# A change to a kernel

A Trainium2 kernel in raw Bass. Each change is traced through the code before it is run; then its result is given, and at the end why.

## The inputs

From the reference program:

~~~python
kernel_name = 'mk_macaron_d1_jaxref_r8_14dc1d'
~~~

The reference program's inputs, by name, type and shape:

~~~text
L0_attn_x: float32 [8, 256, 128]
L0_attn_WQ: float32 [128, 128]
L0_attn_bQ: float32 [128]
L0_attn_WK: float32 [128, 128]
L0_attn_bK: float32 [128]
L0_attn_WV: float32 [128, 128]
L0_attn_bV: float32 [128]
L0_attn_WO: float32 [8, 128]
L0_attn_bO: float32 [128]
L0_ffn_W_exp: float32 [128, 512]
L0_ffn_b_exp: float32 [512]
L0_ffn_up_weights: float32 [9, 256, 2, 2]
L0_ffn_up_bias: float32 [512]
L0_ffn_down_weights: float32 [9, 256, 2, 2]
L0_ffn_W_con: float32 [512, 128]
L0_ffn_b_con: float32 [128]
L0_ffn_down_bias: float32 [128]
~~~

## The kernel

This version passes the check below. Parts that the changes do not touch are left out, as marked.

~~~python
import concourse.bass as bass
from concourse import mybir
from contextlib import ExitStack
F32 = mybir.dt.float32
BF16 = mybir.dt.bfloat16
ALU = mybir.AluOpType
ACT = mybir.ActivationFunctionType
AX = mybir.AxisListType
B, S, D, H = 8, 256, 128, 16
DH = D // H
HID = 4 * D
C = HID // D
STAGES = HID.bit_length() - 1
EPS = 1e-5
SCALE = float(DH) ** -0.5
MASKED = -1e30
HH = H // 2
HP = HH // 2
J = S // 64
UNITS = 2 * B
PARTS = 3
ROWS = PARTS * PARTS * DH
VW = 32
MAX_AT = {3: 0, 0: 256, 2: 320}
EXP_AT = {3: 0, 0: 64, 1: 320}
def build(nc, x, WQ, bQ, WK, bK, WV, bV, WO, bO, W_exp, b_exp, up_w, up_b, down_w, W_con, b_con, down_b, out):
    ctx = ExitStack()
    with ctx:
        def sb(name, shape, dt=F32):
            return ctx.enter_context(nc.sbuf_tensor(name, shape, dt))
        def sem(name):
            return ctx.enter_context(nc.semaphore(name))
        X = sb("X", [128, B, 2, D])
        HT = sb("HT", [128, B, C, S])
        XNT = sb("XNT", [128, B, S])
        XN = sb("XN", [128, 2, 2, D])
        XN2T = sb("XN2T", [128, S])
        YS = sb("YS", [128, S])
        ST1 = sb("ST1", [128, 2 * B, 6])
        ST = sb("ST", [128, 2, 6])
        VE = sb("VE", [128, 2])
        MV1 = sb("MV1", [128, B, 2, 2])
        RS1 = sb("RS1", [128, B, 2])
        MV = sb("MV", [128, 2, 2])
        RS = sb("RS", [128, 2])
        POW = sb("POW", [128, B * 2])
        WUP = sb("WUP", [128, 2, HID])
        WDT = sb("WDT", [128, 2, HID])
        TM = sb("TM", [128, 2, HID])
        WDN = sb("WDN", [128, C, D])
        BW = sb("BW", [128, STAGES, 1024])
        PR = BW[:, :, :].rearrange("p s n -> p (s n)").bitcast(BF16)[:, 0:B * 2 * PARTS * S]\
# ... lines 53 to 56 left out
        WQP = sb("WQP", [128, D])
        WKP = sb("WKP", [128, D])
        WOs = sb("WOs", [DH + 1, D])
        BV = sb("BV", [128, D])
        BVP = sb("BVP", [128, D // 2])
        ROW = sb("ROW", [C, 2, D])
        RTM = sb("RTM", [C, 2, D])
        RW = sb("RW", [C, STAGES - 2, 256])
        RCOL = sb("RCOL", [8, D])
        COL = sb("COL", [128, 12])
        CW = sb("CW", [128, 2, 2, 4])
        CT = sb("CT", [128, 3, C])
        BUP = sb("BUP", [128, C])
        BQS = sb("BQS", [128, 1])
        BY = sb("BY", [128, 2])
        IDF = sb("IDF", [128, 128])
        IDB = sb("IDB", [128, 128], BF16)
        TRI = sb("TRI", [128, 2, 128])
        MSK = sb("MSK", [128, 2, 4, 64], BF16)
        QKF = sb("QKF", [128, 2, 2, S])
        RES = sb("RES", [128, 2, 2, S])
        QS = sb("QS", [128, 4, HH, S], BF16)
        KS = sb("KS", [128, 4, HH, S], BF16)
        VA = sb("VA", [128, B, 2 * D])
        OWN = sb("OWN", [128, 2])
        VS = sb("VS", [128, 2, H // 2, J, VW])
        PX = HT[:, 0:5, :, :].rearrange("p b c t -> p (b c t)")\
            .rearrange("p (g k n) -> p g k n", g=2, k=5)
        ONES = sb("ONES", [128, 2], BF16)
        PM = sb("PM", [128, 2, 5, 8])
        NM = sb("NM", [128, HP, J])
        NR = sb("NR", [128, HP * J])
        MP = sb("MP", [128, 8, HP * J], BF16)
        ZC = sb("ZC", [128, HP * J])
        EPSC = sb("EPSC", [128, 2])
        HOLD = sb("HOLD", [128, 1])
        HOLDP = sb("HOLDP", [128, 1])
        MT = sb("MT", [PARTS * HP * J, 128], BF16)
        OT = sb("OT", [128, S])
        RD = sb("RD", [128, 2 * HH])
        ZH = sb("ZH", [128, 2, DH, H])
        Z = sb("Z", [128, 2, DH])
        ZT = sb("ZT", [DH + 1, S])
        P = [ctx.enter_context(nc.psum_tensor(f"P{i}", [128, 512], F32)) for i in range(8)]
        scr_q = nc.dram_tensor("scr_q", [B, ROWS + PARTS, H, S], BF16).ap()
        scr_k = nc.dram_tensor("scr_k", [B, PARTS * DH, H, S], BF16).ap()
# ... lines 103 to 117 left out
        ve3_ready = sem("ve3_ready")
# ... lines 119 to 136 left out
        xn1_ready = sem("xn1_ready")
        t1_done = sem("t1_done")
        xnt1_ready = sem("xnt1_ready")
        up1_done = [sem(f"up1_done{c}") for c in range(C)]
        gelu1_done = [sem(f"gelu1_done{c}") for c in range(C)]
        down1_done = sem("down1_done")
        ys1_ready = sem("ys1_ready")
# ... lines 144 to 148 left out
        xn2_ready = sem("xn2_ready")
        t2_done = sem("t2_done")
        xn2t_ready = sem("xn2t_ready")
# ... lines 152 to 171 left out
        mts_ready = sem("mts_ready")
        m_in = [sem(f"m_in{u}") for u in range(4)]
        s2_done = [sem(f"s2_done{k}") for k in range(5)]
        exp_done = [sem(f"exp_done{k}") for k in range(5)]
        pv_done = sem("pv_done")
        ot_ready = sem("ot_ready")
        ott_done = sem("ott_done")
        rd_ready = sem("rd_ready")
        zh_ready = sem("zh_ready")
# ... lines 181 to 184 left out
        x2_done = sem("x2_done")
        st3 = sem("st3")
        mv3_ready = sem("mv3_ready")
        rs3_ready = sem("rs3_ready")
        xn3_ready = sem("xn3_ready")
        t3_done = sem("t3_done")
        xnt3_ready = sem("xnt3_ready")
        up3_done = [sem(f"up3_done{c}") for c in range(C)]
        gelu3_done = [sem(f"gelu3_done{c}") for c in range(C)]
        down3_done = sem("down3_done")
        ys3_ready = sem("ys3_ready")
        yt3_done = sem("yt3_done")
        out_ready = sem("out_ready")
        out_sent = sem("out_sent")
        CONSTS = 6
        up_flat = up_w.rearrange("s k a c -> s (k a c)")
        down_flat = down_w.rearrange("s k a c -> s (k a c)")
        FIRST, LAST = -2, UNITS + 2
        LOOP_FROM, ROUNDS = 5, 2
        def steps(eng, step):
            for s in range(FIRST, LOOP_FROM):
                step(s, s, 0)
            with eng.Fori(0, ROUNDS) as it:
                for s in range(LOOP_FROM, LOOP_FROM + 4):
                    step(s, it * 4 + s, it)
            for s in range(LOOP_FROM + 4 * ROUNDS, LAST + 1):
                step(s, s, 0)
        def batches(eng, step):
            step(0, 0)
            step(1, 1)
            with eng.Fori(0, B // 2 - 2) as it:
                step(it * 2 + 2, 2)
                step(it * 2 + 3, 3)
            step(B - 2, B - 2)
            step(B - 1, B - 1)
        def one(b):
            return bass.ds(b, 1)
        def xb(b):
            return X[:, one(b), :, :].rearrange("p o u d -> p (o u) d")
        def part(b, i):
            return PR[:, one(b), :, i, :].rearrange("p o q t -> p (o q) t")
        def bank(g, k):
            return (5 * g + k) % 2
        def head(par, hp):
            return HP * par + hp
# ... lines 230 to 232 left out
            def load_x(n):
                half = slice(n * B // 2, (n + 1) * B // 2)
                sp.dma_start(X[:, half, :, :].rearrange("p b u d -> p (b u) d"),
                             x[half].rearrange("b (u p) d -> p (b u) d", p=128)).then_inc(x_in[n], 16)
# ... lines 237 to 255 left out
            def load_unit(u, b, half):
                heads = slice(half * HH, (half + 1) * HH)
                sp.dma_start(QS[0:ROWS + PARTS, u, :, :].rearrange("p h t -> p (h t)"),
                             scr_q[one(b), :, heads, :].rearrange("o r h t -> (o r) (h t)"))\
                  .then_inc(stack_in[u], 16)
                src = scr_k[one(b), :, heads, :].rearrange("o r h t -> o r (h t)")
                sp.dma_start(KS[0:ROWS, u, :, :].rearrange("p h t -> p (h t)"),
                             src.to_broadcast([PARTS, PARTS * DH, HH * S])).then_inc(stack_in[u], 16)
# ... lines 264 to 279 left out
            def step(s, t, it):
                g = s + 3
                if 4 <= g < UNITS:
                    sp.wait_ge(s2_done[4], t)
                    load_unit(g % 4, 2 * it + g // 2, g % 2)
                g = s + 1
                if 0 <= g < UNITS:
                    sp.wait_ge(mts_ready, t + 2)
                    for par in range(2):
                        sp.dma_start(QS[ROWS:ROWS + PARTS, g % 4, HP * par:HP * (par + 1), :]
                                     .rearrange("i h t -> i (h t)"),
                                     MT[:, 64 * par:64 * par + 64]).then_inc(m_in[g % 4], 16)
# ... lines 292 to 298 left out
        def _(pool):
            chain = [0]
            def link(ins):
                chain[0] += 1
                ins.then_inc(pool_chain, 1)
                pool.wait_ge(pool_chain, chain[0])
# ... lines 305 to 319 left out
            for s in range(STAGES - 2):
                w = 2 ** s
                y = ROW[:, s % 2, :].rearrange("p (n a w) -> p n a w", a=2, w=w)
                W = RW[:, s, :].rearrange("p (n w a c) -> p n w a c", w=w, a=2, c=2)
# ... lines 324 to 332 left out
            def rstd1(n):
                half = slice(n * B // 2, (n + 1) * B // 2)
                pool.wait_ge(ln1_stats, n + 1)
                link(pool.tensor_scalar(MV1[:, half, :, 1], MV1[:, half, :, 1], EPS, None, ALU.add))
                link(pool.tensor_tensor(RS1[:, half, :].rearrange("p b u -> p (b u)"),
                                        MV1[:, half, :, 1].rearrange("p b u -> p (b u)"), POW[:, 0:B], ALU.pow))
            def xn1(b, n):
                if n >= 2:
                    pool.wait_ge(t1_done, b - 1)
                xn = XN[:, n % 2, :, :]
                pool.tensor_tensor(xn, xb(b), MV1[:, one(b), :, 0:1].rearrange("p o u c -> p (o u) c")
                                   .to_broadcast([128, 2, D]), ALU.subtract).then_inc(xc1_ready, 1)
                pool.wait_ge(xc1_ready, b + 1)
                pool.tensor_tensor(xn, xn, RS1[:, one(b), :].rearrange("p o u -> p (o u)").unsqueeze(2)
                                   .to_broadcast([128, 2, D]), ALU.mult).then_inc(xn1_ready, 1)
# ... lines 348 to 383 left out
            def rstd2(b):
                pool.wait_ge(mv2_ready, b + 1)
                pool.tensor_tensor(VE[:, :], MV[:, :, 1], EPSC[:, :], ALU.add).then_inc(ve2_ready, 1)
                pool.wait_ge(ve2_ready, b + 1)
                pool.tensor_tensor(RS[:, :], VE[:, :], POW[:, 0:2], ALU.pow).then_inc(rs2_ready, 1)
            def half2(b, n):
                if n + 2 < B:
                    rstd2(b + 2)
                pool.wait_ge(part1_done, b + 1)
                if n >= 2:
                    pool.wait_ge(part3_done, b - 1)
                pool.tensor_tensor(RES[:, n % 2, :, :], QKF[:, n % 2, :, :], part(b, 0), ALU.subtract)\
                    .then_inc(res_ready, 1)
            rstd2(0)
            rstd2(1)
            batches(pool, half2)
            def step(s, t, it):
                b = s // 2
                if s % 2 == 0 and 0 <= b < B:
                    if b >= 2:
                        pool.wait_ge(pv_done, t - 2)
                    pool.tensor_tensor(HOLDP[:, :], ZC[:, 0:1], ZC[:, 0:1], ALU.add)
                    n = H // 2 * J
                    pool.tensor_tensor(VS[:, b % 2, :, :, :].rearrange("p a j (c w) -> p (a j) c w", c=2)[:, :, :, 0:DH],
                                       VA[:, one(2 * it + b), :].rearrange("p o (n d) -> p (o n) d", d=DH)
                                       .unsqueeze(2).to_broadcast([128, n, 2, DH]),
                                       OWN[:, :].unsqueeze(1).unsqueeze(3).to_broadcast([128, n, 2, DH]),
                                       ALU.mult).then_inc(vs_ready, 1)
                g = s + 2
                if 0 <= g < UNITS:
                    nm = NM[:, :, :].rearrange("p a j -> p (a j)")
                    pool.wait_ge(nm_ready, t + 3)
                    if g >= 1:
                        pool.wait_ge(mt_done, t + 2)
                    pool.tensor_tensor(MP[:, 0, :], nm, ZC[:, :], ALU.add).then_inc(mp1, 1)
                    pool.wait_ge(mp1, t + 3)
                    pool.tensor_tensor(NR[:, :], nm, MP[:, 0, :], ALU.subtract).then_inc(mp2, 1)
                    pool.wait_ge(mp2, t + 3)
                    pool.tensor_tensor(MP[:, 1, :], NR[:, :], ZC[:, :], ALU.add).then_inc(mp3, 1)
                    pool.wait_ge(mp3, t + 3)
                    pool.tensor_tensor(MP[:, 2, :], NR[:, :], MP[:, 1, :], ALU.subtract).then_inc(mp_ready, 1)
            pool.wait_ge(vb_ready, B)
            pool.wait_ge(own_ready, 2)
            steps(pool, step)
            with pool.Fori(0, B) as b:
                pool.wait_ge(mv3_ready, b + 1)
                pool.tensor_tensor(VE[:, :], MV[:, :, 1], EPSC[:, :], ALU.add).then_inc(ve3_ready, 1)
                pool.wait_ge(ve3_ready, b + 1)
                pool.tensor_tensor(RS[:, :], VE[:, :], POW[:, 0:2], ALU.pow).then_inc(rs3_ready, 1)
        @block.scalar
        def _(act):
            act.dma_start(ROW[:, 0, :], b_exp.rearrange("(c n) -> c n", c=C)).then_inc(row_in, 16)
            act.dma_start(RW[:, :, :], up_flat[0:STAGES - 2].rearrange("s (c n) -> c s n", c=C))\
                .then_inc(row_in, 16)
            act.dma_start(WDN[:, :, :], W_con.rearrange("(c p) e -> p c e", p=128)).then_inc(wcon_in, 16)
            act.dma_start(RCOL[0:C, :], up_b.rearrange("(c n) -> c n", c=C)).then_inc(rcol_in, 16)
            for n, v in ((4, bQ), (5, bK)):
                act.dma_start(RCOL[n:n + 1, :].rearrange("o (d h) -> o d h", h=H),
                              v.rearrange("(o h d) -> o d h", o=1, h=H),
                               allow_slow_non_contiguous=True).then_inc(rcol_in, 16)
            for n, v in ((6, b_con), (7, down_b)):
                act.dma_start(RCOL[n:n + 1, :], v.rearrange("(o n) -> o n", o=1)).then_inc(rcol_in, 16)
# ... lines 446 to 452 left out
            act.wait_ge(wc_t, 1)
            act.activation(WDT[:, 0, :], P[7][:, :], ACT.Copy).then_inc(wdt_ready, 1)
            act.wait_ge(col_t, 1)
            act.activation(COL[:, 0:12], P[6][:, 0:12], ACT.Copy).then_inc(col_ready, 1)
            act.activation(IDB[:, :], IDF[:, :], ACT.Copy).then_inc(idb_ready, 1)
            act.wait_ge(tri_ready, 2)
            for par in range(2):
                rows = slice(64 * par, 64 * par + 64)
                for m in range(2):
                    act.activation(MSK[rows, m, :, :], TRI[rows, m, 64 * par:64 * par + 64].unsqueeze(1)
                                   .to_broadcast([64, 4, 64]), ACT.Copy).then_inc(msk_ready, 1)
            def gelu(b, c, up_done, gelu_done):
                act.wait_ge(up_done[c], b + 1)
                act.activation(HT[:, one(b), c, :].rearrange("p o t -> p (o t)"), P[1 + c][:, 0:S],
                               ACT.Gelu, bias=BUP[:, c:c + 1]).then_inc(gelu_done[c], 1)
            def xnt(b, t_done, ready):
                act.wait_ge(t_done, b + 1)
                act.activation(XNT[:, one(b), :].rearrange("p o t -> p (o t)"), P[0][:, 0:S], ACT.Copy)\
                   .then_inc(ready, 1)
            def ys(b, down_done, ready):
                act.wait_ge(down_done, b + 1)
                act.activation(YS[:, :], P[5][:, 0:S], ACT.Identity, bias=BY[:, 1:2], scale=0.5)\
                   .then_inc(ready, 1)
            xnt(0, t1_done, xnt1_ready)
            act.wait_ge(bias_ready, 3)
            xnt(1, t1_done, xnt1_ready)
            def gelus1(b, n):
                gelu(b, 0, up1_done, gelu1_done)
                gelu(b, 1, up1_done, gelu1_done)
                if n + 2 < B:
                    xnt(b + 2, t1_done, xnt1_ready)
                gelu(b, 2, up1_done, gelu1_done)
                gelu(b, 3, up1_done, gelu1_done)
            gelus1(0, 0)
            with act.Fori(1, B - 2) as b:
                gelus1(b, 1)
# ... lines 489 to 491 left out
            for dst, w in ((WQP, WQs), (WKP, WKs)):
                act.activation(dst[:, :].rearrange("k (d h) -> k d h", h=H),
                               w[:, :].rearrange("k (h d) -> k d h", h=H), ACT.Copy).then_inc(wqk_ready, 1)
            def ys1(b, first=False):
                if not first:
                    act.wait_ge(yt1_done, b)
                ys(b, down1_done, ys1_ready)
            def xn2t(b, first=False):
                if not first:
                    act.wait_ge(v_done, b)
                act.wait_ge(t2_done, b + 1)
                act.activation(XN2T[:, :], P[0][:, 0:S], ACT.Copy).then_inc(xn2t_ready, 1)
            def qk(b, n):
                if n >= 2:
                    act.wait_ge(res_ready, b - 1)
                if n == 0:
                    act.wait_ge(dn_stage, STAGES)
                act.wait_ge(qk_done, b + 1)
                for m, (bias, scale) in enumerate(((BQS[:, :], SCALE), (COL[:, 9:10], 1.0))):
                    for dst in (QKF[:, n % 2, m, :], part(b, 0)[:, m, :]):
                        ins = act.activation(dst, P[7][:, m * S:(m + 1) * S], ACT.Identity,
                                             bias=bias, scale=scale)
                ins.then_inc(part1_done, 1)
            def half2(b, n):
                xn2t(b, n == 0)
                if n + 2 < B:
                    ys1(b + 2)
                qk(b, n)
# ... lines 520 to 522 left out
            def exps(g, k, t):
                act.wait_ge(s2_done[k], t)
                act.activation(PX[:, g % 2, k, :], P[2 + bank(g, k)][:, :], ACT.Exp).then_inc(exp_done[k], 1)
            def step(s, t, it):
                def ex(k):
                    if 0 <= s < UNITS:
                        exps(s, k, t + 1)
                if 0 <= s < UNITS and s >= 2:
                    act.wait_ge(pv_done, t - 1)
                ex(0)
                g = s + 1
                if 0 <= g < UNITS:
                    act.wait_ge(mt_done, t + 2)
                    if g >= 1:
                        act.wait_ge(m_in[s % 4], (it + (s // 4 + 1)) * 32)
                    act.activation(MT[:, :], P[5][0:PARTS * HP * J, 0:64].bitcast(BF16), ACT.Copy)\
                       .then_inc(mts_ready, 1)
                ex(1)
                ex(2)
                ex(3)
                b = (s - 3) // 2
                if s % 2 and 0 <= b < B:
                    act.wait_ge(zt_done, 2 * it + (b + 1))
                    if b >= 1:
                        act.wait_ge(wo_done, 2 * it + b)
                    act.activation(ZT[0:DH, :], P[7][0:DH, 0:S], ACT.Copy).then_inc(zts_ready, 1)
                if 0 <= s - 1 < UNITS:
                    act.wait_ge(pv_done, t)
                    if s >= 2:
                        act.wait_ge(ott_done, t - 1)
                    act.activation(OT[:, :], P[4][:, 0:S], ACT.Copy).then_inc(ot_ready, 1)
                ex(4)
            steps(act, step)
            def ys3(b, first=False):
                if not first:
                    act.wait_ge(yt3_done, b)
                ys(b, down3_done, ys3_ready)
            def ffn2(b, n):
                gelu(b, 0, up3_done, gelu3_done)
                gelu(b, 1, up3_done, gelu3_done)
                if n + 2 < B:
                    xnt(b + 2, t3_done, xnt3_ready)
                gelu(b, 2, up3_done, gelu3_done)
                gelu(b, 3, up3_done, gelu3_done)
                if n >= 1:
                    ys3(b - 1, n == 1)
            xnt(0, t3_done, xnt3_ready)
            xnt(1, t3_done, xnt3_ready)
            batches(act, ffn2)
            ys3(B - 1)
        @block.vector
        def _(dve):
            chain = [0]
            def link(ins):
                chain[0] += 1
                ins.then_inc(dve_chain, 1)
                dve.wait_ge(dve_chain, chain[0])
            def stats1(half):
                dve.wait_ge(x_in[half], 16)
                tiles = range(half * B, half * B + B)
                for n in tiles:
                    ins = dve.bn_stats(ST1[:, n, :], X[:, n // 2, n % 2, :])
                link(ins)
                for n in tiles:
                    ins = dve.bn_aggr(MV1[:, n // 2, n % 2, :], ST1[:, n, :])
                ins.then_inc(ln1_stats, 1)
# ... lines 589 to 592 left out
            def stage(W, y, o, w, transposed, done):
                yv = y.rearrange("p (n a w) -> p n a w", a=2, w=w)
                Wv = W.rearrange("p (n w a c) -> p n w a c", w=w, a=2, c=2)
                for i in range(2):
                    wv = Wv[:, :, :, :, i].rearrange("p n w a -> p n a w") if not transposed else \
                        Wv[:, :, :, i, :].rearrange("p n w a -> p n a w")
                    ins = dve.tensor_tensor(TM[:, i, :].rearrange("p (n a w) -> p n a w", a=2, w=w), wv,
                                            yv[:, :, i:i + 1, :].to_broadcast([128, HID // (2 * w), 2, w]), ALU.mult)
                link(ins)
                ins = dve.tensor_tensor(o, TM[:, 0, :], TM[:, 1, :], ALU.add)
                done(ins)
# ... lines 604 to 606 left out
                def done(ins):
                    ins.then_inc(up_stage, 1)
                    dve.wait_ge(up_stage, s + 1)
# ... lines 610 to 614 left out
                def done(ins):
                    ins.then_inc(dn_stage, 1)
                    dve.wait_ge(dn_stage, n + 1)
# ... lines 618 to 621 left out
            def stats(b, st_done, mv_done):
                for u in range(2):
                    ins = dve.bn_stats(ST[:, u, :], X[:, one(b), u, :].rearrange("p o d -> p (o d)"))
                ins.then_inc(st_done, 1)
                dve.wait_ge(st_done, b + 1)
                dve.memset(HOLD[:, :], 0.0)
                for u in range(2):
                    ins = dve.bn_aggr(MV[:, u, :], ST[:, u, :])
                ins.then_inc(mv_done, 1)
            def normalise(b, n, rs_ready, left, ready):
                if n >= 2:
                    dve.wait_ge(left, b - 1)
                dve.wait_ge(rs_ready, b + 1)
                for u in range(2):
                    ins = dve.tensor_scalar(XN[:, n % 2, u, :], X[:, one(b), u, :].rearrange("p o d -> p (o d)"),
                                            MV[:, u, 0:1], RS[:, u:u + 1], ALU.subtract, ALU.mult)
                ins.then_inc(ready, 1)
            def x1_stats(b):
                dve.wait_ge(yt1_done, b + 1)
                dve.tensor_tensor(xb(b), xb(b), P[6][:, 0:S].rearrange("p (u d) -> p u d", u=2), ALU.add)\
                   .then_inc(x1_done, 1)
                dve.wait_ge(x1_done, b + 1)
                dve.memset(HOLD[:, :], 0.0)
                stats(b, st2, mv2_ready)
            def v_blocks(b):
                dve.wait_ge(v_done, b + 1)
                dve.tensor_tensor(VA[:, one(b), :].rearrange("p o (a j d) -> p (o a) j d", j=J, d=DH),
                                  P[1][:, 0:S].rearrange("p (j a d) -> p a j d", j=J, d=DH),
                                  BVP[:, :].rearrange("p (a d) -> p a d", d=DH).unsqueeze(2)
                                  .to_broadcast([128, H // 2, J, DH]), ALU.add).then_inc(vb_ready, 1)
            def parts(b, n):
                dve.wait_ge(res_ready, b + 1)
                dve.tensor_copy(part(b, 1), RES[:, n % 2, :, :]).then_inc(part2_done, 1)
                dve.wait_ge(part2_done, b + 1)
                dve.tensor_tensor(part(b, 2), RES[:, n % 2, :, :], part(b, 1), ALU.subtract)\
                   .then_inc(part3_done, 1)
# ... lines 658 to 663 left out
            def norm2(b, n):
                normalise(b, n, rs2_ready, t2_done, xn2_ready)
            def half2(b, n):
                v_blocks(b)
                if n + 2 < B:
                    x1_stats(b + 2)
                if n >= 1:
                    parts(b - 1, n - 1)
                if n + 2 < B:
                    norm2(b + 2, n + 2)
# ... lines 674 to 678 left out
            def maxima(g, k, t):
                dve.wait_ge(s1_done[k], t)
                dve.tensor_reduce(PM[:, g % 2, k, :], P[bank(g, k)][:, :].rearrange("p (n w) -> p n w", w=64),
                                  AX.X, ALU.max).then_inc(max_done[k], 1)
            def step(s, t, it):
                def mx(k):
                    if 0 <= s + 2 < UNITS:
                        maxima(s + 2, k, t + 3)
                mx(0)
                b = (s - 4) // 2
                if s % 2 == 0 and 0 <= b < B:
                    dve.wait_ge(wo_done, 2 * it + (b + 1))
                    x = xb(2 * it + b)
                    dve.tensor_tensor(x, x, P[7][:, S:2 * S].rearrange("p (u d) -> p u d", u=2), ALU.add)\
                       .then_inc(x2_done, 1)
                mx(1)
                mx(2)
                g = s - 2
                if 0 <= g < UNITS:
                    dve.wait_ge(ott_done, t - 1)
                    o = P[6][:, 0:2 * 128].rearrange("p (n w) -> p n w", w=VW // 2)
                    dve.reciprocal(RD[:, :], o[:, :, DH]).then_inc(rd_ready, 1)
                    dve.wait_ge(rd_ready, t - 1)
                    at = HH * (g % 2)
                    dve.tensor_tensor(ZH[:, :, :, at:at + HH].rearrange("p u d h -> p u h d"),
                                      P[6][:, 0:2 * 128].rearrange("p (u h w) -> p u h w", u=2, w=VW // 2)[:, :, :, 0:DH],
                                      RD[:, :].rearrange("p (u h) -> p u h", u=2).unsqueeze(3)
                                      .to_broadcast([128, 2, HH, DH]), ALU.mult).then_inc(zh_ready, 1)
                    if g % 2:
                        dve.wait_ge(zh_ready, t - 1)
                        if g >= 2:
                            dve.wait_ge(zt_done, 2 * it + g // 2)
                        dve.tensor_reduce(Z[:, :, :].rearrange("p u d -> p (u d)"),
                                          ZH[:, :, :, :].rearrange("p u d h -> p (u d) h"),
                                          AX.X, ALU.add).then_inc(z_ready, 1)
                mx(3)
                mx(4)
                g = s + 2
                if 0 <= g < UNITS:
                    if g >= 1:
                        dve.wait_ge(mp2, t + 2)
                    dve.wait_ge(max_done[4], t + 3)
                    pm = PM[:, g % 2, :, :]
                    for j, of in ((3, pm[:, 0:HP, 0:4]), (0, pm[:, 0:HP, 4:5]), (2, pm[:, 0:HP, 5:8]),
                                  (1, pm[:, HP, :].rearrange("p (a j) -> p a j", j=2))):
                        ins = dve.tensor_reduce(NM[:, :, j], of, AX.X, ALU.max, negate=True)
                    ins.then_inc(nm_ready, 1)
            steps(dve, step)
            dve.wait_ge(x2_done, B)
            def ln3(b, n):
                stats(b, st3, mv3_ready)
                normalise(b, n, rs3_ready, t3_done, xn3_ready)
            def result(b):
                dve.wait_ge(yt3_done, b + 1)
                dve.tensor_tensor(xb(b), xb(b), P[6][:, 0:S].rearrange("p (u d) -> p u d", u=2), ALU.add)\
                   .then_inc(out_ready, 1)
            def ffn2(b, n):
                if n + 2 < B:
                    ln3(b + 2, n + 2)
                if n >= 2:
                    result(b - 2)
            ln3(0, 0)
            ln3(1, 1)
            batches(dve, ffn2)
            result(B - 2)
            result(B - 1)
        @block.tensor
        def _(pe):
            pe.wait_ge(id_ready, 1)
# ... lines 748 to 752 left out
            pe.wait_ge(row_folded, 1)
            pe.transpose(P[6][:, 0:C], ROW[:, (STAGES - 2) % 2, :], IDF[0:C, 0:C])
            pe.transpose(P[6][:, C:C + 8], RCOL[:, :], IDF[0:8, 0:8]).then_inc(col_t, 1)
            def t_x(b, ready, left, done, first=False, slot=0):
                pe.wait_ge(ready, b + 1)
                if not first:
                    pe.wait_ge(left, b)
                for u in range(2):
                    ins = pe.transpose(P[0][:, u * 128:(u + 1) * 128], XN[:, slot, u, :], IDF[:, :])
                ins.then_inc(done, 1)
            def up(b, c, ready, gelu_done, done, first=False):
                if c == 0:
                    pe.wait_ge(ready, b + 1)
                if not first:
                    pe.wait_ge(gelu_done[c], b)
                pe.matmul(P[1 + c][:, 0:S], WUP[:, STAGES % 2, c * 128:(c + 1) * 128],
                          XNT[:, one(b), :].rearrange("p o t -> p (o t)"), start=True, stop=True)\
                  .then_inc(done[c], 1)
            def down(b, gelu_done, ys_ready, done, first=False):
                if not first:
                    pe.wait_ge(ys_ready, b)
                for c in range(C):
                    pe.wait_ge(gelu_done[c], b + 1)
                    ins = pe.matmul(P[5][:, 0:S], WDN[:, c, :],
                                    HT[:, one(b), c, :].rearrange("p o t -> p (o t)"),
                                    start=c == 0, stop=c == C - 1)
                ins.then_inc(done, 1)
            def t_y(b, ys_ready, left, done, first=False):
                pe.wait_ge(ys_ready, b + 1)
                if not first:
                    pe.wait_ge(left, b)
                for u in range(2):
                    ins = pe.transpose(P[6][:, u * 128:(u + 1) * 128], YS[:, u * 128:(u + 1) * 128], IDF[:, :])
                ins.then_inc(done, 1)
            def up1(b, c, first=False):
                up(b, c, xnt1_ready, gelu1_done, up1_done, first)
            def t_x1(b, n):
                t_x(b, xn1_ready, xnt1_ready, t1_done, n == 0, n % 2)
            def half1(b, n):
                up1(b, 0, n == 0)
                up1(b, 1, n == 0)
                if n + 2 < B:
                    t_x1(b + 2, n + 2)
                up1(b, 2, n == 0)
                up1(b, 3, n == 0)
            t_x1(0, 0)
            t_x1(1, 1)
            pe.wait_ge(up_stage, STAGES)
            batches(pe, half1)
            pe.wait_ge(dn_stage, STAGES)
            for c in range(C):
                ins = pe.transpose(P[7][:, c * 128:(c + 1) * 128],
                                   WDT[:, STAGES % 2, c * 128:(c + 1) * 128], IDF[:, :])
            ins.then_inc(wdn_t, 1)
            pe.wait_ge(wdn_ready, 1)
            def t_x2(b, n):
                t_x(b, xn2_ready, xn2t_ready, t2_done, n == 0, n % 2)
            def qkv(b, first=False):
                pe.wait_ge(xn2t_ready, b + 1)
                if not first:
                    pe.wait_ge(part1_done, b)
                for n, w in enumerate((WQP, WKP)):
                    ins = pe.matmul(P[7][:, n * S:(n + 1) * S], w[:, :], XN2T[:, :], start=True, stop=True)
                ins.then_inc(qk_done, 1)
                if not first:
                    pe.wait_ge(vb_ready, b)
                for j in range(J):
                    for par in range(2):
                        w = WVs[:, :].rearrange("k (f c n) -> k f c n", f=2, c=2)[:, :, par, :]
                        ins = pe.matmul(P[1][64 * par:64 * par + 64, 64 * j:64 * j + 64],
                                        XN2T[:, 64 * j:64 * j + 64], w, start=True, stop=True)
                ins.then_inc(v_done, 1)
            pe.wait_ge(wqk_ready, 2)
            def down1(b, first=False):
                down(b, gelu1_done, ys1_ready, down1_done, first)
            def t_y1(b, first=False):
                t_y(b, ys1_ready, x1_done, yt1_done, first)
            def half2(b, n):
                t_x2(b, n)
                if n + 2 < B:
                    down1(b + 2)
                qkv(b, n == 0)
                if n + 2 < B:
                    t_y1(b + 2)
# ... lines 837 to 845 left out
            def mask(ps, m, cols, first):
                n = cols // 64
                return pe.matmul(ps, IDB[:, :], MSK[:, m, 0:n, :], start=first, stop=False, skip_group_check=True)
# ... lines 849 to 895 left out
            def pv(g, t, it):
# ... lines 897 to 899 left out
                if g >= 1:
                    pe.wait_ge(ot_ready, t - 1)
                for i in range(J):
                    for hp in range(HP):
# ... lines 904 to 906 left out
                                        VS[:, g // 2 % 2, HP * (g % 2) + hp, i, :], px,
                                        start=i == 0, stop=i == J - 1)
                ins.then_inc(pv_done, 1)
            def step(s, t, it):
                def s1(k):
                    if 0 <= s + 2 < UNITS:
                        scores_max(s + 2, k, t + 3, it)
                def s2(k):
                    if 0 <= s < UNITS:
                        scores_exp(s, k, t + 1, it)
                s1(0)
                s2(0)
                s1(1)
                if 0 <= s + 1 < UNITS:
                    pe.wait_ge(mp_ready, t + 2)
                    if s + 1 >= 1:
                        pe.wait_ge(mts_ready, t + 1)
                    pe.transpose(P[5][:, 0:64].bitcast(BF16),
                                 MP[:, :, :].rearrange("p i n -> p (i n)"), IDB[:, :]).then_inc(mt_done, 1)
                s2(1)
                if 0 <= s - 2 < UNITS:
                    pe.wait_ge(ot_ready, t - 1)
                    if s - 2 >= 1:
                        pe.wait_ge(zh_ready, t - 2)
                    for u in range(2):
                        ins = pe.transpose(P[6][:, u * 128:(u + 1) * 128], OT[:, u * 128:(u + 1) * 128], IDF[:, :])
                    ins.then_inc(ott_done, 1)
                s1(2)
                s2(2)
                s1(3)
                s2(3)
                s1(4)
                b = (s - 3) // 2
                has_z = s % 2 and 0 <= b < B
                if has_z:
                    pe.wait_ge(z_ready, 2 * it + (b + 1))
                    for u in range(2):
                        ins = pe.transpose(P[7][0:DH, u * 128:(u + 1) * 128], Z[:, u, :], IDF[:, :])
                    ins.then_inc(zt_done, 1)
                if 0 <= s - 1 < UNITS:
                    pv(s - 1, t, it)
                s2(4)
                if has_z:
                    pe.wait_ge(zts_ready, 2 * it + (b + 1))
                    if b >= 1:
                        pe.wait_ge(x2_done, 2 * it + b)
                    for u in range(2):
                        ins = pe.matmul(P[7][:, S + u * 128:S + (u + 1) * 128], ZT[:, u * 128:(u + 1) * 128],
                                        WOs[:, :], start=True, stop=True)
                    ins.then_inc(wo_done, 1)
            steps(pe, step)
            def t_x3(b, n):
                t_x(b, xn3_ready, xnt3_ready, t3_done, n == 0, n % 2)
            def down3(b, first=False):
                down(b, gelu3_done, ys3_ready, down3_done, first)
            def t_y3(b, first=False):
                t_y(b, ys3_ready, out_ready, yt3_done, first)
            def ffn2(b, n):
                for c in range(C):
                    if c == 2 and n + 2 < B:
                        t_x3(b + 2, n + 2)
                    if c == 2 and n >= 2:
                        t_y3(b - 2, n == 2)
                    up(b, c, xnt3_ready, gelu3_done, up3_done, n == 0)
                if n >= 1:
                    down3(b - 1, n == 1)
            t_x3(0, 0)
            t_x3(1, 1)
            batches(pe, ffn2)
            t_y3(B - 2)
            down3(B - 1)
            t_y3(B - 1)
_INS = ["x", "WQ", "bQ", "WK", "bK", "WV", "bV", "WO", "bO"]
_FFN = ["W_exp", "b_exp", "up_weights", "up_bias", "down_weights", "W_con", "b_con", "down_bias"]
def kernel(**inputs):
# ... lines 982 to 987 left out
    for name in ["L0_attn_" + n for n in _INS] + ["L0_ffn_" + n for n in _FFN]:
        a = np.ascontiguousarray(inputs[name])
        arrays[name] = a
        args.append(nc.dram_tensor(name, a.shape, mb.dt.from_np(a.dtype), kind="ExternalInput").ap())
    out = nc.dram_tensor("out", (B, S, D), F32, kind="ExternalOutput").ap()
# ... lines 993 to 995 left out
~~~

## The check

Each version is built for the chip and then run in the instruction-level simulator with its race detector on. The run must end, and the outputs must be finite and agree with the reference within bounds. A version can fail by a data race, a semaphore race, a deadlock, NaN or inf, wrong values, a read of memory that it has not written, or a refusal by the build. The simulator fills memory that was never written with NaN and refuses most reads of bytes that still belong to an earlier tile. The race detector takes semaphore waits and drains, with what follows from them, as order. Queue order serves between TensorE's matmuls and transposes, except in the row-tile case below; on another engine it does not order a compute instruction's write after an earlier compute instruction's read, whatever the distance. It also counts as data races, when nothing orders them, two engines on one PSUM bank and 32-partition quadrant, reads included; two matmuls from different row tiles of one tiling mode into one bank and quadrant; and two Pool instructions in which different Q7 cores both read or both write the same 16 partitions, the cores being counted from each operand's start partition. A wait on an engine's compute instruction covers its earlier compute instructions. Most reads of SBUF or PSUM bytes last written under another tensor's name are refused, padding included.

## Change 1, to the kernel above

~~~diff
--- before.py
+++ after.py
@@ -397,8 +397,15 @@
             rstd2(0)
             rstd2(1)
             batches(pool, half2)
+            def rstd3(b):
+                pool.wait_ge(mv3_ready, b + 1)
+                pool.tensor_tensor(VE[:, :], MV[:, :, 1], EPSC[:, :], ALU.add).then_inc(ve3_ready, 1)
+                pool.wait_ge(ve3_ready, b + 1)
+                pool.tensor_tensor(RS[:, :], VE[:, :], POW[:, 0:2], ALU.pow).then_inc(rs3_ready, 1)
             def step(s, t, it):
                 b = s // 2
+                if s % 2 and 5 <= s < 2 * B + 1:
+                    rstd3(2 * it + (s - 5) // 2)
                 if s % 2 == 0 and 0 <= b < B:
                     if b >= 2:
                         pool.wait_ge(pv_done, t - 2)
@@ -425,11 +432,8 @@
             pool.wait_ge(vb_ready, B)
             pool.wait_ge(own_ready, 2)
             steps(pool, step)
-            with pool.Fori(0, B) as b:
-                pool.wait_ge(mv3_ready, b + 1)
-                pool.tensor_tensor(VE[:, :], MV[:, :, 1], EPSC[:, :], ALU.add).then_inc(ve3_ready, 1)
-                pool.wait_ge(ve3_ready, b + 1)
-                pool.tensor_tensor(RS[:, :], VE[:, :], POW[:, 0:2], ALU.pow).then_inc(rs3_ready, 1)
+            rstd3(B - 2)
+            rstd3(B - 1)
         @block.scalar
         def _(act):
             act.dma_start(ROW[:, 0, :], b_exp.rearrange("(c n) -> c n", c=C)).then_inc(row_in, 16)
@@ -461,28 +465,28 @@
                 for m in range(2):
                     act.activation(MSK[rows, m, :, :], TRI[rows, m, 64 * par:64 * par + 64].unsqueeze(1)
                                    .to_broadcast([64, 4, 64]), ACT.Copy).then_inc(msk_ready, 1)
-            def gelu(b, c, up_done, gelu_done):
+            def gelu(b, c, ps, up_done, gelu_done):
                 act.wait_ge(up_done[c], b + 1)
-                act.activation(HT[:, one(b), c, :].rearrange("p o t -> p (o t)"), P[1 + c][:, 0:S],
+                act.activation(HT[:, one(b), c, :].rearrange("p o t -> p (o t)"), ps[:, 0:S],
                                ACT.Gelu, bias=BUP[:, c:c + 1]).then_inc(gelu_done[c], 1)
-            def xnt(b, t_done, ready):
+            def xnt(b, ps, t_done, ready):
                 act.wait_ge(t_done, b + 1)
-                act.activation(XNT[:, one(b), :].rearrange("p o t -> p (o t)"), P[0][:, 0:S], ACT.Copy)\
+                act.activation(XNT[:, one(b), :].rearrange("p o t -> p (o t)"), ps[:, 0:S], ACT.Copy)\
                    .then_inc(ready, 1)
-            def ys(b, down_done, ready):
+            def ys(b, ps, down_done, ready):
                 act.wait_ge(down_done, b + 1)
-                act.activation(YS[:, :], P[5][:, 0:S], ACT.Identity, bias=BY[:, 1:2], scale=0.5)\
+                act.activation(YS[:, :], ps[:, 0:S], ACT.Identity, bias=BY[:, 1:2], scale=0.5)\
                    .then_inc(ready, 1)
-            xnt(0, t1_done, xnt1_ready)
+            xnt(0, P[0], t1_done, xnt1_ready)
             act.wait_ge(bias_ready, 3)
-            xnt(1, t1_done, xnt1_ready)
+            xnt(1, P[0], t1_done, xnt1_ready)
             def gelus1(b, n):
-                gelu(b, 0, up1_done, gelu1_done)
-                gelu(b, 1, up1_done, gelu1_done)
+                gelu(b, 0, P[1], up1_done, gelu1_done)
+                gelu(b, 1, P[2], up1_done, gelu1_done)
                 if n + 2 < B:
-                    xnt(b + 2, t1_done, xnt1_ready)
-                gelu(b, 2, up1_done, gelu1_done)
-                gelu(b, 3, up1_done, gelu1_done)
+                    xnt(b + 2, P[0], t1_done, xnt1_ready)
+                gelu(b, 2, P[3], up1_done, gelu1_done)
+                gelu(b, 3, P[4], up1_done, gelu1_done)
             gelus1(0, 0)
             with act.Fori(1, B - 2) as b:
                 gelus1(b, 1)
@@ -495,7 +499,7 @@
             def ys1(b, first=False):
                 if not first:
                     act.wait_ge(yt1_done, b)
-                ys(b, down1_done, ys1_ready)
+                ys(b, P[5], down1_done, ys1_ready)
             def xn2t(b, first=False):
                 if not first:
                     act.wait_ge(v_done, b)
@@ -523,6 +527,18 @@
             def exps(g, k, t):
                 act.wait_ge(s2_done[k], t)
                 act.activation(PX[:, g % 2, k, :], P[2 + bank(g, k)][:, :], ACT.Exp).then_inc(exp_done[k], 1)
+            def ffn2(b, n):
+                for c in range(C):
+                    gelu(b, c, P[c], up3_done, gelu3_done)
+                    if c == 1 and n >= 1:
+                        ys3(b - 1, n == 1)
+                if n == 2:
+                    for m in range(B - 2, B):
+                        xnt(m, P[5][:, S:2 * S], t3_done, xnt3_ready)
+            def ys3(b, first=False):
+                if not first:
+                    act.wait_ge(yt3_done, b)
+                ys(b, P[4], down3_done, ys3_ready)
             def step(s, t, it):
                 def ex(k):
                     if 0 <= s < UNITS:
@@ -539,6 +555,9 @@
                        .then_inc(mts_ready, 1)
                 ex(1)
                 ex(2)
+                b = (s - 6) // 2
+                if s % 2 == 0 and 0 <= b < B - 2:
+                    xnt(2 * it + b, P[5][:, S:2 * S], t3_done, xnt3_ready)
                 ex(3)
                 b = (s - 3) // 2
                 if s % 2 and 0 <= b < B:
@@ -552,23 +571,12 @@
                         act.wait_ge(ott_done, t - 1)
                     act.activation(OT[:, :], P[4][:, 0:S], ACT.Copy).then_inc(ot_ready, 1)
                 ex(4)
+                if s >= UNITS:
+                    ffn2(s - UNITS, s - UNITS)
             steps(act, step)
-            def ys3(b, first=False):
-                if not first:
-                    act.wait_ge(yt3_done, b)
-                ys(b, down3_done, ys3_ready)
-            def ffn2(b, n):
-                gelu(b, 0, up3_done, gelu3_done)
-                gelu(b, 1, up3_done, gelu3_done)
-                if n + 2 < B:
-                    xnt(b + 2, t3_done, xnt3_ready)
-                gelu(b, 2, up3_done, gelu3_done)
-                gelu(b, 3, up3_done, gelu3_done)
-                if n >= 1:
-                    ys3(b - 1, n == 1)
-            xnt(0, t3_done, xnt3_ready)
-            xnt(1, t3_done, xnt3_ready)
-            batches(act, ffn2)
+            with act.Fori(3, B - 1) as b:
+                ffn2(b, 3)
+            ffn2(B - 1, B - 1)
             ys3(B - 1)
         @block.vector
         def _(dve):
@@ -680,11 +688,22 @@
                 dve.wait_ge(s1_done[k], t)
                 dve.tensor_reduce(PM[:, g % 2, k, :], P[bank(g, k)][:, :].rearrange("p (n w) -> p n w", w=64),
                                   AX.X, ALU.max).then_inc(max_done[k], 1)
+            def stats3(b):
+                dve.wait_ge(x2_done, b + 1)
+                dve.memset(HOLD[:, :], 0.0)
+                stats(b, st3, mv3_ready)
+            def result(b):
+                dve.wait_ge(yt3_done, b + 1)
+                dve.tensor_tensor(xb(b), xb(b), P[6][:, 0:S].rearrange("p (u d) -> p u d", u=2), ALU.add)\
+                   .then_inc(out_ready, 1)
             def step(s, t, it):
                 def mx(k):
                     if 0 <= s + 2 < UNITS:
                         maxima(s + 2, k, t + 3)
                 mx(0)
+                b = (s - 5) // 2
+                if s % 2 and 0 <= b < B - 2:
+                    stats3(2 * it + b)
                 b = (s - 4) // 2
                 if s % 2 == 0 and 0 <= b < B:
                     dve.wait_ge(wo_done, 2 * it + (b + 1))
@@ -712,6 +731,9 @@
                                           ZH[:, :, :, :].rearrange("p u d h -> p (u d) h"),
                                           AX.X, ALU.add).then_inc(z_ready, 1)
                 mx(3)
+                b = (s - 6) // 2
+                if s % 2 == 0 and 0 <= b < B - 2:
+                    normalise(2 * it + b, b % 2, rs3_ready, t3_done, xn3_ready)
                 mx(4)
                 g = s + 2
                 if 0 <= g < UNITS:
@@ -723,25 +745,15 @@
                                   (1, pm[:, HP, :].rearrange("p (a j) -> p a j", j=2))):
                         ins = dve.tensor_reduce(NM[:, :, j], of, AX.X, ALU.max, negate=True)
                     ins.then_inc(nm_ready, 1)
+                if s > UNITS:
+                    b = B - 2 + s - UNITS - 1
+                    stats3(b)
+                    normalise(b, b, rs3_ready, t3_done, xn3_ready)
+                if s == UNITS + 2:
+                    result(0)
             steps(dve, step)
-            dve.wait_ge(x2_done, B)
-            def ln3(b, n):
-                stats(b, st3, mv3_ready)
-                normalise(b, n, rs3_ready, t3_done, xn3_ready)
-            def result(b):
-                dve.wait_ge(yt3_done, b + 1)
-                dve.tensor_tensor(xb(b), xb(b), P[6][:, 0:S].rearrange("p (u d) -> p u d", u=2), ALU.add)\
-                   .then_inc(out_ready, 1)
-            def ffn2(b, n):
-                if n + 2 < B:
-                    ln3(b + 2, n + 2)
-                if n >= 2:
-                    result(b - 2)
-            ln3(0, 0)
-            ln3(1, 1)
-            batches(dve, ffn2)
-            result(B - 2)
-            result(B - 1)
+            with dve.Fori(1, B) as b:
+                result(b)
         @block.tensor
         def _(pe):
             pe.wait_ge(id_ready, 1)
@@ -753,27 +765,27 @@
             pe.wait_ge(row_folded, 1)
             pe.transpose(P[6][:, 0:C], ROW[:, (STAGES - 2) % 2, :], IDF[0:C, 0:C])
             pe.transpose(P[6][:, C:C + 8], RCOL[:, :], IDF[0:8, 0:8]).then_inc(col_t, 1)
-            def t_x(b, ready, left, done, first=False, slot=0):
+            def t_x(b, ps, ready, left, done, first, slot):
                 pe.wait_ge(ready, b + 1)
                 if not first:
                     pe.wait_ge(left, b)
                 for u in range(2):
-                    ins = pe.transpose(P[0][:, u * 128:(u + 1) * 128], XN[:, slot, u, :], IDF[:, :])
+                    ins = pe.transpose(ps[:, u * 128:(u + 1) * 128], XN[:, slot, u, :], IDF[:, :])
                 ins.then_inc(done, 1)
-            def up(b, c, ready, gelu_done, done, first=False):
+            def up(b, c, ps, ready, gelu_done, done, first=False):
                 if c == 0:
                     pe.wait_ge(ready, b + 1)
                 if not first:
                     pe.wait_ge(gelu_done[c], b)
-                pe.matmul(P[1 + c][:, 0:S], WUP[:, STAGES % 2, c * 128:(c + 1) * 128],
+                pe.matmul(ps[:, 0:S], WUP[:, STAGES % 2, c * 128:(c + 1) * 128],
                           XNT[:, one(b), :].rearrange("p o t -> p (o t)"), start=True, stop=True)\
                   .then_inc(done[c], 1)
-            def down(b, gelu_done, ys_ready, done, first=False):
+            def down(b, ps, gelu_done, ys_ready, done, first=False):
                 if not first:
                     pe.wait_ge(ys_ready, b)
                 for c in range(C):
                     pe.wait_ge(gelu_done[c], b + 1)
-                    ins = pe.matmul(P[5][:, 0:S], WDN[:, c, :],
+                    ins = pe.matmul(ps[:, 0:S], WDN[:, c, :],
                                     HT[:, one(b), c, :].rearrange("p o t -> p (o t)"),
                                     start=c == 0, stop=c == C - 1)
                 ins.then_inc(done, 1)
@@ -785,9 +797,9 @@
                     ins = pe.transpose(P[6][:, u * 128:(u + 1) * 128], YS[:, u * 128:(u + 1) * 128], IDF[:, :])
                 ins.then_inc(done, 1)
             def up1(b, c, first=False):
-                up(b, c, xnt1_ready, gelu1_done, up1_done, first)
+                up(b, c, P[1 + c], xnt1_ready, gelu1_done, up1_done, first)
             def t_x1(b, n):
-                t_x(b, xn1_ready, xnt1_ready, t1_done, n == 0, n % 2)
+                t_x(b, P[0], xn1_ready, xnt1_ready, t1_done, n == 0, n % 2)
             def half1(b, n):
                 up1(b, 0, n == 0)
                 up1(b, 1, n == 0)
@@ -806,7 +818,7 @@
             ins.then_inc(wdn_t, 1)
             pe.wait_ge(wdn_ready, 1)
             def t_x2(b, n):
-                t_x(b, xn2_ready, xn2t_ready, t2_done, n == 0, n % 2)
+                t_x(b, P[0], xn2_ready, xn2t_ready, t2_done, n == 0, n % 2)
             def qkv(b, first=False):
                 pe.wait_ge(xn2t_ready, b + 1)
                 if not first:
@@ -824,7 +836,7 @@
                 ins.then_inc(v_done, 1)
             pe.wait_ge(wqk_ready, 2)
             def down1(b, first=False):
-                down(b, gelu1_done, ys1_ready, down1_done, first)
+                down(b, P[5], gelu1_done, ys1_ready, down1_done, first)
             def t_y1(b, first=False):
                 t_y(b, ys1_ready, x1_done, yt1_done, first)
             def half2(b, n):
@@ -907,6 +919,22 @@
                                         VS[:, g // 2 % 2, HP * (g % 2) + hp, i, :], px,
                                         start=i == 0, stop=i == J - 1)
                 ins.then_inc(pv_done, 1)
+            def t_x3(b, n):
+                t_x(b, P[5][:, S:2 * S], xn3_ready, xnt3_ready, t3_done, n == 0, n % 2)
+            def down3(b, first=False):
+                down(b, P[4], gelu3_done, ys3_ready, down3_done, first)
+            def t_y3(b, first=False):
+                t_y(b, ys3_ready, out_ready, yt3_done, first)
+            def up3(b, n, chunks):
+                for c in chunks:
+                    up(b, c, P[c], xnt3_ready, gelu3_done, up3_done, n == 0)
+            def ffn2(b, n):
+                up3(b, n, range(0, 2))
+                if n >= 2:
+                    t_y3(b - 2, n == 2)
+                up3(b, n, range(2, 4))
+                if n >= 1:
+                    down3(b - 1, n == 1)
             def step(s, t, it):
                 def s1(k):
                     if 0 <= s + 2 < UNITS:
@@ -931,11 +959,18 @@
                     for u in range(2):
                         ins = pe.transpose(P[6][:, u * 128:(u + 1) * 128], OT[:, u * 128:(u + 1) * 128], IDF[:, :])
                     ins.then_inc(ott_done, 1)
+                b = (s - 6) // 2
+                if s % 2 == 0 and 0 <= b < B - 2:
+                    t_x3(2 * it + b, b)
                 s1(2)
                 s2(2)
                 s1(3)
                 s2(3)
                 s1(4)
+                if s == UNITS:
+                    pe.wait_ge(exp_done[4], UNITS)
+                if UNITS <= s <= UNITS + 1:
+                    up3(s - UNITS, s - UNITS, range(0, 2))
                 b = (s - 3) // 2
                 has_z = s % 2 and 0 <= b < B
                 if has_z:
@@ -954,25 +989,20 @@
                         ins = pe.matmul(P[7][:, S + u * 128:S + (u + 1) * 128], ZT[:, u * 128:(u + 1) * 128],
                                         WOs[:, :], start=True, stop=True)
                     ins.then_inc(wo_done, 1)
+                if UNITS <= s <= UNITS + 1:
+                    up3(s - UNITS, s - UNITS, range(2, 4))
+                if s == UNITS + 1:
+                    pe.wait_ge(ot_ready, UNITS)
+                    down3(0, True)
+                if s == UNITS + 2:
+                    pe.wait_ge(zh_ready, UNITS)
+                    ffn2(2, 2)
+                    for b in range(B - 2, B):
+                        t_x3(b, b)
             steps(pe, step)
-            def t_x3(b, n):
-                t_x(b, xn3_ready, xnt3_ready, t3_done, n == 0, n % 2)
-            def down3(b, first=False):
-                down(b, gelu3_done, ys3_ready, down3_done, first)
-            def t_y3(b, first=False):
-                t_y(b, ys3_ready, out_ready, yt3_done, first)
-            def ffn2(b, n):
-                for c in range(C):
-                    if c == 2 and n + 2 < B:
-                        t_x3(b + 2, n + 2)
-                    if c == 2 and n >= 2:
-                        t_y3(b - 2, n == 2)
-                    up(b, c, xnt3_ready, gelu3_done, up3_done, n == 0)
-                if n >= 1:
-                    down3(b - 1, n == 1)
-            t_x3(0, 0)
-            t_x3(1, 1)
-            batches(pe, ffn2)
+            with pe.Fori(3, B - 1) as b:
+                ffn2(b, 3)
+            ffn2(B - 1, B - 1)
             t_y3(B - 2)
             down3(B - 1)
             t_y3(B - 1)
~~~

### Trace

1. Hunks in order.
 - Pool: `rstd3` replaces the closing `Fori`. It is called at odd steps 5..15, then for 6 and 7 (VE, RS, MV; mv3_ready, ve3_ready, rs3_ready).
 - ACT helpers: `gelu`, `xnt` and `ys` take the PSUM tile as an argument; phase 1 passes the old banks.
 - ACT: `ffn2` and `ys3` move ahead of `step`, reading P[0..3] and P[4]. `xnt` from P[5][:, S:2S] goes between `ex(2)` and `ex(3)` at even s from 6; tail calls at s >= 16.
 - DVE: `stats3` after `mx(0)` at odd s from 5; `normalise` between `mx(3)` and `mx(4)` at even s from 6; tail work at 17 and 18; `result` loop.
 - PE helpers: bank arguments.
 - PE: `t_x3` into P[5][:, S:2S] before `s1(2)` at even s from 6; `up3`, `down3` and `ffn2` in steps 16..18, then a loop.

2. Step arithmetic. UNITS = 16, FIRST = -2, LAST = 18. Steps -2..4 are unrolled, 5..8 run twice (t = 5..12, it = 0, 1), and 13..18 are unrolled with it = 0. Pool `rstd3(2 * it + (s - 5) // 2)` gives 0, 1, 2, 3 in the loop and 4, 5 at s = 13, 15. At s = 17 the test `s < 2 * B + 1` is false, and the calls for 6 and 7 follow. DVE `stats3` gives 0..5 likewise, with 6 at s = 17 and 7 at s = 18. The counts agree: eight increments each of mv3_ready and rs3_ready.

3. Is step 5, the first with new work, safe? DVE `stats3(0)` waits `x2_done >= 1`, which DVE itself raised in step 4. The wait covers earlier DVE instructions, so X is written and ST is free. In `stats`, `dve.wait_ge(st_done, b + 1)` also precedes the MV write, covering older MV reads by `normalise`. Pool then waits `mv3_ready >= 1` and writes VE and RS. DVE read the old RS before that increment, and its `rs2_ready` waits cover Pool's own older VE reads. PE in step 5 needs `mp_ready >= 7`, made in Pool's step 4, so Pool's new wait holds nothing back. Step 5 closes.

4. Does step 6 proceed on PE? There s = 6, t = 6, it = 0, b = (6 - 6) // 2 = 0, and PE meets `t_x3(0, 0)`. It begins with `pe.wait_ge(ready, b + 1)`, that is xn3_ready >= 1. The call stands after the `ott_done` block and before `s1(2)`, `s2(2)`, `s1(3)`, `s2(3)`, `s1(4)`. PE's instruction stream therefore stops at this wait until DVE raises xn3_ready.

5. Who raises xn3_ready? Only `normalise(..., rs3_ready, t3_done, xn3_ready)`. The first such call is DVE step 6, with b = (6 - 6) // 2 = 0, placed after `mx(3)`. The calls at s = 17 and 18 come later in the same stream. So xn3_ready = 1 requires DVE to pass `mx(0)`, the x2 add, `mx(1)`, `mx(2)`, the unit-4 Z work and `mx(3)` of step 6.

6. What does `mx(2)` of step 6 wait for? `maxima(s + 2, k, t + 3)` is `maxima(8, 2, 9)`, which executes `dve.wait_ge(s1_done[2], 9)`. PE's matching call is `scores_max(s + 2, k, t + 3, it)`, one per k per step from s = -2. Through step 5 that is eight calls (-2..5), for units 0..7; the ninth, for unit 8, is `s1(2)` of step 6. `scores_max` is partly left out. The call counting still fits the printed wait: at s = -2 DVE waits for 1 after PE's first call, and a maximum over unit 8's bank has to follow that unit's matmuls. `s1(2)` stands behind `t_x3(0, 0)` on PE.

7. Closing the loop: PE waits at xn3_ready >= 1; DVE's `normalise(0)` stands behind `mx(2)` and `mx(3)`; these need s1_done[2] and s1_done[3] at 9; PE issues those matmuls only after `t_x3(0, 0)`. Can reordering inside PE free it? The Trainium skill's tensor-engine page says matmuls start and complete in program order, and only LDWEIGHTS is pulled ahead. The later matmuls cannot pass the transpose's wait. Could another engine release either side? ACT's `xnt(0, ...)` waits t3_done >= 1, which also comes from `t_x3(0, 0)`, and Pool only raises rs3_ready. Nothing does: a cycle of PE and DVE, independent of timing.

8. Do the other slot guards hold, setting the cycle aside? In `normalise(2 * it + b, b % 2, ...)`, n is 0 or 1, so `left` is never waited on in this call. For b = 2 at t = 10, XN slot 0 was read by `t_x3(0)` in PE step 6; DVE has already waited s1_done[3] >= 13, raised after it. At s = 14 and 16 the `wo_done` waits of 6 and 7, from PE steps 13 and 15, cover steps 10 and 12. At 17 and 18, n = 6 and 7, so t3_done is waited on. This closes.

9. `t_x3` with n == 0 in the loop also skips the `left` wait at it = 1 (b = 2, t = 10). PE has just passed `pe.wait_ge(mts_ready, t + 1)` = 11, raised by ACT's MT copy in step 9, after `xnt(1)` in step 8. That P[5] reuse is ordered.

10. A second P[5] question: does ACT's MT copy of step 6, reading P[5][0:48, 0:64], finish before `t_x3(0)` writes the same bank? The printed waits between them are `zh_ready`, `ot_ready` and `xn3_ready`, none raised by that copy. `scores_exp`, which runs `s2(1)` in between, is partly left out, so this stays undecided. It would matter only once `t_x3` could issue, and it cannot.

11. Tail banks: `up3` chunk 0 at s = 16 follows `pe.wait_ge(exp_done[4], UNITS)`, covering earlier exps on P[2] and P[3]; `down3(0)` into P[4] follows `ot_ready >= 16`; `t_y3(0)` into P[6] follows `zh_ready >= 16`. All come after step 6 and are not reached.

12. Weighing: the undecided P[5] overlap is merely possible and later. The step 6 cycle is certain on every schedule. The forecast is that execution stops in step 6, with PE waiting for xn3_ready = 1 and DVE for s1_done[2] = 9.

Verdict before the run: it deadlocks (chance of passing: 3 in 100).

### Result

The version deadlocked.

~~~text
DeadlockException: Deadlock detected!
simulate(): machine quiescent with 11 timeline(s) still parked — deadlock:
  Core 0: PE waits for DVE, DVE waits for PE.
  The program has branches, so an instruction said to be still to come may never run.
  Core 0: PE is stuck at I-3401 (Matmult, kernel.py:773): xn3_ready (Sem232) is 0 and must be >= 1. DVE I-1953 (TensorScalarPtr, kernel.py:644) would add 1, but comes 6 instructions after I-1942, where DVE is stuck; 5 more instructions would add to it.
  Core 0: DVE is stuck at I-1942 (TensorReduce, kernel.py:689): s1_done2 (Sem190) is 8 and must be >= 9. PE I-3269 (Matmult, kernel.py:880) adds 1 on each pass of its loop, and PE is stuck in that loop at I-3401; 4 more instructions would add to it.
  Core 0: ACT is stuck at I-1147 (Activation, kernel.py:529): s2_done2 (Sem211) is 6 and must be >= 7. PE I-3278 (Matmult, kernel.py:903) adds 1 on each pass of its loop, and PE is stuck in that loop at I-3401; 6 more instructions would add to it.
  Core 0: SP is stuck at I-4242 (FusedRegOps, just before kernel.py:258): s2_done4 (Sem213) is 6 and must be >= 7. PE I-3344 (Matmult, kernel.py:
~~~

## Trying a fix

Steps 4 to 7 found this: PE at `t_x3(0, 0)` lacks xn3_ready 1, DVE in `mx(2)` has s1_done2 at 8 of 9, and ACT's s2_done2 is a consequence. SP's entry is cut. The transposes must follow `s1(3)`; after `s1(4)` both score streams run ahead.

~~~diff
--- before.py
+++ after.py
@@ -960,7 +960,4 @@
                         ins = pe.transpose(P[6][:, u * 128:(u + 1) * 128], OT[:, u * 128:(u + 1) * 128], IDF[:, :])
                     ins.then_inc(ott_done, 1)
-                b = (s - 6) // 2
-                if s % 2 == 0 and 0 <= b < B - 2:
-                    t_x3(2 * it + b, b)
                 s1(2)
                 s2(2)
@@ -968,4 +965,7 @@
                 s2(3)
                 s1(4)
+                b = (s - 6) // 2
+                if s % 2 == 0 and 0 <= b < B - 2:
+                    t_x3(2 * it + b, b)
                 if s == UNITS:
                     pe.wait_ge(exp_done[4], UNITS)
~~~

DVE now reaches `normalise` and ACT reaches `xnt` before either needs work behind `t_x3`. On P[5], `s2(3)` likely waits for `ex(1)`, which follows the MT copy, and the next step's `s2(0)` for `ex(3)`, which follows `xnt`. Both waits are left out. The tail's counts close when recounted, though no run has reached it yet; an unseen race there is the main risk, and success remains likelier. Chance of passing: 83 in 100.

The patched version passed the check.

The pass bears out the cause: with `t_x3` behind `s1(4)` the PE and DVE cycle is gone and the tail completes; a chip was not tried. "Both score streams run ahead" leaves out `s2(4)`, which still comes after `t_x3`. The P[5] order was guessed from left-out waits. The patch cures the fault, giving up only `t_x3`'s place before `s1(2)`.

## Why change 1 failed

The rule comes from the code and the message: a wait on one in-order stream must not need work queued behind it through another engine. The tensor-engine page of the Trainium skill adds that matmuls start in program order. Before the change `t_x3` and its `normalise` calls stood after `steps`, with no maxima left to wait for.

A chip would hang too: the skill's page on hangs lists unsatisfiable semaphore waits as a cause. The hang on a chip is not run.

The trace in hindsight. The forecast was right, and steps 4 to 7 decided it. A detail of steps 6 and 10 is false: they call `scores_max` and `scores_exp` partly left out, but neither definition is printed at all. Step 6 rested on its count of eight calls, and the printed value 8 settles it. Step 10's doubt, whether ACT's MT copy ends before `t_x3` writes P[5], stays open for the failing order, since `t_x3` never issued there. In the patched version, where `t_x3` also follows `s2(3)`, the race detector found nothing. The tail orders of step 11 first ran in the patched version, and passed.

To carry over. When work is interleaved into a step that several engines walk together, place each new wait so that its producer needs, directly or through other engines, nothing that the waiting engine issues after the wait.
